# A change to a kernel

A Trainium2 kernel in raw Bass. Each change is traced through the code before it is run; then its result is given, and at the end why.

## The inputs

From the reference program:

~~~python
kernel_name = 'mk_vit_tower_cls_d1_tok_img768_r4_f1ec3d'
~~~

The reference program's inputs, by name, type and shape:

~~~text
x: float32 [64, 3, 96, 96]
cls_tok: float32 [1, 1, 192]
L0_tok_W: float32 [192, 768]
L0_tok_b: float32 [192]
L0_attn_qkv_w: float32 [576, 192]
L0_attn_qkv_b: float32 [576]
L0_attn_ln_g: float32 [192]
L0_attn_ln_b: float32 [192]
L0_ffn_f_know: float32 [128, 192, 128]
L0_ffn_r_know: float32 [128, 128, 192]
L0_ffn_W_fk: float32 [192, 64]
L0_ffn_b_fk: float32 [64]
L0_ffn_W_rk: float32 [192, 64]
L0_ffn_b_rk: float32 [64]
L0_ffn_emb_fk: float32 [128, 64]
L0_ffn_emb_rk: float32 [128, 64]
~~~

## The kernel

This version passes the check below. Parts that the changes do not touch are left out, as marked.

~~~python
import numpy as np
import concourse.bass as bass
from concourse import mybir
from contextlib import ExitStack
F32 = mybir.dt.float32
BF16 = mybir.dt.bfloat16
I32 = mybir.dt.int32
U32 = mybir.dt.uint32
ALU = mybir.AluOpType
ACT = mybir.ActivationFunctionType
AX = mybir.AxisListType
BATCH, CH, IMG, PATCH = 64, 3, 96, 16
HP = IMG // PATCH
TOK = HP * HP + 1
D = 192
DH = D // 2
HEADS, HD = 12, 16
HEADS_PER_QUAD = 4
QUADS = HEADS // HEADS_PER_QUAD
HALVES = 2
# ... lines 21 to 23 left out
G_IMG = 8
GROUPS = BATCH // G_IMG
TILES = G_IMG // 2
SPAN = 64 + TOK
PAD = TOK + 2
SUB = G_IMG // 2 * CH * HP
LINE = PATCH * IMG
VG = 3
VGROUPS = HEADS // VG
VW = HD + 1
EXPERTS, RANK, DS, TOPK = 128, 128, 64, 4
TOKENS = BATCH * TOK
ROWS = 128
# ... lines 37 to 41 left out
BATCHES = ((0, READY[4]), (READY[4], TTILES))
# ... lines 43 to 45 left out
SB = 2
# ... lines 47 to 51 left out
SLOTS = BLOCKS * W
PHASES = ((0, 0), (0, 1), (1, 0), (1, 1))
DEPTH = (4, 2)
CHUNK = 16
def tiles_of(g):
    return list(range(READY[g - 1], READY[g])) if g >= 1 else []
def ring_order():
    uses = [("pixels", 0, u) for u in range(4)]
    uses += [("project", 0, n) for n in range(2)] + [("pixels", 1, u) for u in range(4)]
# ... lines 61 to 70 stand in the diff
def tower(nc, x, cls_tok, tok_w, tok_b, qkv_w, qkv_b, ln_g, ln_b,
          f_know, r_know, w_fk, b_fk, w_rk, b_rk, emb_fk, emb_rk, out):
    ctx = ExitStack()
    with ctx:
        phase = [ctx]
        def sb(name, shape, dt=F32):
            return phase[0].enter_context(nc.sbuf_tensor(name, shape, dt))
        def sem(name):
            return ctx.enter_context(nc.semaphore(name))
        bank = [ctx.enter_context(nc.psum_tensor(f"bank{i}", [128, 512], F32)) for i in range(8)]
        h2_dram = nc.dram_tensor("h2_dram", [PTOK, D], F32, kind="Internal").ap()
        wide_dram = [nc.dram_tensor(f"wide_dram{b}", [SLOTS, D], F32, kind="Internal").ap() for b in range(2)]
        mid_dram = [nc.dram_tensor(f"mid_dram{b}", [SLOTS, RANK], F32, kind="Internal").ap() for b in range(2)]
        ident = sb("ident", [128, 128])
        ones = sb("ones", [128, 128])
        before = sb("before", [128, 128], BF16)
        after = sb("after", [128, 128], BF16)
# ... lines 88 to 91 left out
        r_mat = sb("r_mat", [DH + 1, 2, 2 * EXPERTS])
# ... lines 93 to 111 left out
        qk_scale = sb("qk_scale", [128, 2])
# ... lines 113 to 115 left out
        qkv_nat = sb("qkv_nat", [DH, 6, D])
        qk_brow = sb("qk_brow", [1, 2 * D])
        v_brow = sb("v_brow", [1, D])
        emb = sb("emb", [128, 2, DS])
        emb_sq = sb("emb_sq", [128, 2, DS])
        emb_n2 = sb("emb_n2", [128, 2])
        emb_a = sb("emb_a", [128, 2])
        emb_y = sb("emb_y", [128, 2])
        emb_t = sb("emb_t", [128, 2])
        emb_n1 = sb("emb_n1", [128, 2])
        emb_inv = sb("emb_inv", [128, 2])
        emb_nrm = sb("emb_nrm", [128, 2, DS])
        embT = sb("embT", [DS, 2, EXPERTS])
        wr_nat = sb("wr_nat", [DH, 2, 2, DS])
        wrT = sb("wrT", [DS, 2, D])
        br_col = sb("br_col", [DS, 2])
# ... lines 132 to 147 left out
        x2T = [sb(f"x2T{i}", [DH + 1, 2, ROWS]) for i in range(3)]
# ... lines 149 to 156 left out
        va = sb("va", [128, TILES + 3])
        rr = sb("rr", [128, TILES + 3])
        rt = sb("rt", [128, TILES + 3])
# ... lines 160 to 174 left out
        base_b = sb("base_b", [128, 2 * EXPERTS])
        passed = sb("passed", [128, 2, BLOCKS], BF16)
        srank = sb("srank", [ROWS, 2 * EXPERTS])
        slotf = [sb(f"slotf{i}", [ROWS, 2 * TOPK]) for i in range(2)]
        phase[0] = ExitStack()
# ... lines 180 to 192 stand in the diff
        v_bias = sb("v_bias", [SPAN, D])
        h = sb("h", [SPAN, TILES, D])
# ... lines 195 to 205 stand in the diff
        probs = sb("probs", [SPAN, 2, HEADS, TOK])
        probsT = sb("probsT", [VG * TOK, 2, VGROUPS, SPAN])
        rsum = sb("rsum", [SPAN, HEADS])
        att = sb("att", [SPAN, HEADS, HD])
        h2 = sb("h2", [SPAN, TILES, D])
        phase[0].close()
        phase[0] = ExitStack()
        matrices = sb("matrices", [128, EXPERTS * 256])
# ... lines 214 to 219 stand in the diff
        cls_loaded = sem("cls_loaded")
        pool_step = sem("pool_step")
        consts = sem("consts")
        zeroed = [sem(f"zeroed{i}") for i in range(4)]
        tail_zeroed = sem("tail_zeroed")
        setup_ps = sem("setup_ps")
        setup_ev = sem("setup_ev")
        dve_step = sem("dve_step")
        embn_ready = sem("embn_ready")
        lines_loaded = [sem(f"lines_loaded{s}") for s in range(2)]
        ring_filled = sem("ring_filled")
        ring_emptied = sem("ring_emptied")
        queries_filled = sem("queries_filled")
# ... lines 233 to 238 left out
        emb_y_step = sem("emb_y_step")
# ... lines 240 to 247 left out
        h_ready = sem("h_ready")
        res_ready = sem("res_ready")
        res_used = sem("res_used")
# ... lines 251 to 254 left out
        cat_ready = sem("cat_ready")
        quad_ready = sem("quad_ready")
        v_filled = sem("v_filled")
        v_masked = sem("v_masked")
        scores_done = sem("scores_done")
# ... lines 260 to 266 left out
        stored = sem("stored")
# ... lines 268 to 270 left out
        one_row = sem("one_row")
# ... lines 272 to 286 left out
        f_loaded = sem("f_loaded")
# ... lines 288 to 304 left out
        f_view = f_know.rearrange("n (p j) r -> p n (j r)", j=2)
        r_view = r_know.rearrange("n r d -> r n d")
        @block.sync
        def _(sp):
            sp.sem_inc(stored, 1)
            for p in range(4):
                for r in range(RING):
# ... lines 312 to 341 stand in the diff
                        n = g - groups[0]
                        sp.dma_start(view[:, n * k:(n + 1) * k, :], zeros[:, None, :].to_broadcast([128, k, ZW]))\
                          .then_inc(zeroed[i], 16)
            def store_group(g):
                sp.wait_ge(h2_ready, TILES * (g + 1))
                for a in range(2):
                    rows = h2_dram[bass.ds(g * G_IMG * TOK, G_IMG * TOK), :]
                    view = rows.rearrange("(t a n) d -> n t a d", a=2, n=TOK)
                    sp.dma_start(view[:, :, a, :], h2[64 * a:64 * a + TOK]).then_inc(stored, 16)
            def load_lines(g1):
                for s in range(2):
                    sp.wait_ge(patches_ready, 2 * (g1 - 1) + s + 1)
                    row = g1 * (2 * SUB) + s * SUB
                    sp.dma_start(lines[s][:], lines_view[bass.ds(row, SUB), :]).then_inc(lines_loaded[s], 16)
# ... lines 356 to 358 left out
            def reload(g):
                sp.wait_ge(stored, 32 * (g + 1) + 1)
                if g > 0:
                    sp.wait_ge(h2r_loaded, 16 * g)
# ... lines 363 to 379 stand in the diff
                out_width = (RANK, D)[layer]
                used = sp.value_load(steps_used[0:1, b, layer:layer + 1], min_val=1, max_val=STEPS)
                def load(s, r):
                    rows = src[bass.ds((s * RING + r) * (SB * ROWS), SB * ROWS), :]
                    sp.dma_start(xs[r][:, :, 0:width], rows.rearrange("(k p) d -> p k d", p=ROWS))\
# ... lines 385 to 387 left out
                def store(s, r, copied):
                    sp.wait_ge(y_copied[ph], copied)
# ... lines 390 to 392 left out
                with sp.Fori(0, STEPS - 1) as s, sp.If(s + 1 < used):
                    for r in range(RING):
                        sp.wait_ge(t_filled[ph], s * RING + r + 1)
# ... lines 396 to 399 left out
                for r in range(RING):
                    sp.wait_ge(y_stored[ph][r], used * 16 + 1)
                sp.sem_inc(experts_done[ph], 1)
            sp.wait_ge(plan_ev[0], 4)
            for t in range(*BATCHES[0]):
                sp.wait_ge(scattered[t], 64)
            sp.wait_ge(plan_ev[1], 4)
            expert_rows(0)
            sp.wait_ge(scattered[-1], 64 * (BATCHES[1][1] - BATCHES[1][0]))
            expert_rows(1)
            for n in range(0, EXPERTS, CHUNK):
                dst = matrices[:, n * D:(n + CHUNK) * D].rearrange("p (n k) -> p n k", k=D)
                sp.dma_start(dst, r_view[:, n:n + CHUNK, :]).then_inc(r_loaded, 16)
            for b in range(2):
                for i in range(2):
                    sp.wait_ge(mid_out[i], 64 * len(range(i, BATCHES[b][1], 2)))
# ... lines 416 to 422 left out
        def _(pool):
            step = [0]
            def link(ins):
                step[0] += 1
                ins.then_inc(pool_step, 1)
                pool.wait_ge(pool_step, step[0])
# ... lines 429 to 456 left out
            def regroup(g1, s):
# ... lines 458 to 462 left out
                for half in range(HALVES):
                    w = LINE // HALVES
                    src = lines[s][:, half * w:(half + 1) * w].rearrange("q (r w c) -> q w r c", r=8, c=PATCH)
                    dst = patches[s][:, half].rearrange("q w (r c) -> q w r c", c=PATCH)
                    last = pool.tensor_copy(dst, src)
                last.then_inc(patches_ready, 1)
            def sums(g, k):
# ... lines 470 to 473 left out
                else:
                    pool.wait_ge(ring_emptied, 2 + RING_USE["project", g, 1] + 1)
                    pool.wait_ge(queries_padded, g + 1)
                half = qk_pad[g % 2][64:128, q * n:(q + 1) * n, :]
                if k == 0:
                    pool.wait_ge(patches_ready, 2 * min(g + 2, GROUPS))
                    pool.wait_ge(res_ready, max(g, 1))
                else:
                    pool.wait_ge(cat_ready, 2 * g + 1)
                pool.tensor_tensor(qk_sum[64:128], half[:, :, 0:TOK], half[:, :, 2:PAD], ALU.add).then_inc(sums_ready, 1)
                pool.wait_ge(sums_ready, 2 * g + k + 1)
                pool.tensor_tensor(half[:, :, 1:1 + TOK], half[:, :, 1:1 + TOK], qk_sum[64:128], ALU.add)\
                    .then_inc(cat_ready, 1)
                if k == 1:
                    pool.wait_ge(cat_ready, 2 * g + 2)
            def residual(g):
                pool.wait_ge(h_ready, 2 * (g + 1))
                pool.wait_ge(res_used, g + 1)
                pool.tensor_tensor(h_res[:], h[:], v_bias[:, None, :].to_broadcast([SPAN, TILES, D]),
                                   ALU.add).then_inc(res_ready, 1)
# ... lines 494 to 501 left out
            for s in range(2):
                regroup(0, s)
            head_masks()
            for s in range(2):
                regroup(1, s)
            routing_constants()
            residual(0)
            sums(0, 0)
            sums(0, 1)
            for s in range(2):
                regroup(2, s)
            def scatter_x2(b, t):
                if t == BATCHES[b][0]:
                    pool.wait_ge(zeroed[b], 16 * 3)
# ... lines 516 to 534 left out
            def scatter_mid(b, t):
                pool.wait_ge(mid_ready, t + 1)
                take(pool)
                for e in range(TOPK):
                    pool.indirect_dma_start(mid_dram[b],
                                            bass.IndirectOffsetOnAxis(ap=slots[:, t, TOPK + e:TOPK + e + 1], axis=0),
                                            comb[t % 2][:], None).then_inc(mid_out[t % 2], 16)
            for b, (lo, hi) in enumerate(BATCHES):
                for t in range(lo, hi):
# ... lines 544 to 550 stand in the diff
                for t in range(lo, min(lo + 2, hi)):
                    gather(0, b, t)
                for t in range(lo, hi):
# ... lines 554 to 562 left out
                        take(pool)
                    gather(1, b, t)
        @block.tensor
# ... lines 566 to 572 stand in the diff
            def room():
                if fills[0] >= 4:
                    pe.wait_ge(setup_ev, fills[0] - 3)
                return fill_banks[fills[0]]
# ... lines 577 to 583 left out
            def projection_weights():
                for c in range(6):
                    b = room()
                    for j in range(2):
# ... lines 588 to 593 stand in the diff
                        last = pe.transpose(b[0:DS, (2 * r + j) * DH:(2 * r + j + 1) * DH], wr_nat[:, r, j, :],
                                            ident[0:DH, 0:DH])
# ... lines 596 to 602 stand in the diff
                        pe.matmul(b[:, n:n + 1], w_qkT[:, j, cols], b_col[:, j:j + 1], start=j == 0, stop=False)
                    last = pe.matmul(b[:, n:n + 1], qk_brow[0:1, cols], ones[0:1, 0:1], start=False, stop=True)
                filled(last)
                b = room()
                for j in range(2):
# ... lines 608 to 631 stand in the diff
                for half in range(HALVES):
                    u = RING_USE["pixels", g1, 2 * s + half]
                    pe.wait_ge(ring_emptied, u + 1)
                    cols = bank[u % 2][:, 0:HP * SUB].rearrange("p (k b c y v) -> p k v b c y", k=CH, b=4, c=CH, y=HP)
                    for w in range(HP):
                        last = pe.transpose(cols[:, w % CH, w // CH], patches[s][:, half, w, :], ident[0:SUB, 0:SUB])
                    last.then_inc(ring_filled, 1)
            def embed(g1, j, first):
                f, t = divmod(j, 2)
                if j == 0:
                    pe.wait_ge(ring_emptied, RING_USE["pixels", g1, 3] + 3)
                if t == 0 and not first:
                    pe.wait_ge(xnT_copied, 2 * (g1 - 1) + f + 1)
                    if g1 >= 2:
                        pe.wait_ge(o_read, TILES * (g1 - 2) + 2 + f + 2)
                for kt in range(CH * HALVES):
                    c, half = divmod(kt, HALVES)
                    last = pe.matmul(bank[2 + 3 * f][:, t * D:(t + 1) * D],
                                     pixT[:, half, c, 2 * j:2 * j + 2, :].rearrange("p a n -> p (a n)"),
                                     tok_wT[:, kt, :], start=kt == 0, stop=kt == CH * HALVES - 1)
                if t == 1:
                    last.then_inc(patch_done, 1)
            def turn_xn(g):
                for j in range(TILES):
                    f, t = divmod(j, 2)
                    pe.wait_ge(xn_ready, TILES * g + j + 1)
                    if t == 0 and not (isinstance(g, int) and g == 0):
                        pe.wait_ge(v_masked, 4 * g - 1 + f)
                    for k in range(2):
                        last = pe.transpose(bank[2 + 3 * f][0:DH, k * 256 + t * 128:k * 256 + t * 128 + SPAN],
                                            xn[:, j, k * DH:(k + 1) * DH], ident[0:SPAN, 0:SPAN])
                    if t == 1:
                        last.then_inc(xn_transposed, 1)
            def project(g, n):
# ... lines 666 to 668 left out
                if n < 2:
                    pe.wait_ge(ring_emptied, RING_USE["project", g, n] + 1)
                    dst = bank[RING_USE["project", g, n] % 2]
                else:
                    pe.wait_ge(pT_copied, TILES * g + 1)
                    dst = bank[7]
# ... lines 675 to 677 left out
                last.then_inc(ring_filled if n < 2 else queries_filled, 1)
            def project_values(g, embedding):
                pe.wait_ge(rep_ready, g + 1)
                for m in range(G_IMG):
# ... lines 682 to 684 left out
                    elif t == 0 and embedding:
                        pe.wait_ge(h_ready, 2 * (g + 1) + f + 1)
# ... lines 687 to 730 left out
            def route_transpose(t):
                u = RING_USE["turned", t, 0]
                pe.wait_ge(x2t_ready, t + 1)
                pe.wait_ge(ring_emptied, u + 1)
                src = x2b[:, t, :] if t < BATCHES[0][1] else x2t[t % 3][:]
                for j in range(2):
                    last = pe.transpose(bank[u % 2][0:DH, j * ROWS:(j + 1) * ROWS], src[:, j * DH:(j + 1) * DH], ident[:])
                last.then_inc(ring_filled, 1)
# ... lines 739 to 746 left out
            def ranks(t, mat, done):
                first = t in (BATCHES[0][0], BATCHES[1][0])
# ... lines 749 to 773 left out
            def attention(g):
                more = GROUPS - 1 - g
                ts = tiles_of(g)
# ... lines 777 to 804 left out
                    ranks_after(old[2])
                attend(g, 1)
                turn(g, 3)
# ... lines 808 to 851 stand in the diff
            pe.wait_ge(consts, 4)
            last_tiles, end_tiles = tiles_of(GROUPS - 1), tiles_of(GROUPS)
            for t in end_tiles:
                route_transpose(t)
# ... lines 856 to 865 left out
            pe.wait_ge(o_read, TILES * GROUPS + 1)
            pe.wait_ge(scores_read, TILES * GROUPS + 2)
# ... lines 868 to 908 left out
            for ph in range(4):
                if ph == 0:
                    pe.wait_ge(plan_ev[1], 4)
                    pe.wait_ge(f_loaded, 16 * (EXPERTS // CHUNK))
                if ph == 2:
                    pe.wait_ge(r_loaded, 16 * (EXPERTS // CHUNK))
                experts(ph)
        @block.scalar
        def _(act):
            act.sem_inc(ring_emptied, 2)
# ... lines 919 to 922 left out
            act.wait_ge(consts, 1)
# ... lines 924 to 928 left out
            def pixels(g1):
                for u in range(4):
                    s, half = divmod(u, 2)
                    n = RING_USE["pixels", g1, u]
                    act.wait_ge(ring_filled, n + 1)
                    if u == 0 and not (isinstance(g1, int) and g1 == 0):
                        act.wait_ge(patch_done, 2 * g1)
                    src = bank[n % 2][:, 0:HP * SUB].rearrange("p (k b n) -> p k b n", k=CH, b=4)
                    dst = pixT[:, half, :, s * 4:(s + 1) * 4, 1:TOK]
                    act.activation(dst, src, ACT.Copy).then_inc(ring_emptied, 1)
            def copy_xnT(g):
                for f in range(2):
                    act.wait_ge(xn_transposed, 2 * g + f + 1)
                    src = bank[2 + 3 * f][0:DH, :].rearrange("p (k a n) -> p k a n", k=2, a=4)[:, :, :, 0:TOK]
                    act.activation(xnT[:, :, 4 * f:4 * f + 4, :], src, ACT.Copy).then_inc(xnT_copied, 1)
            def replicate(g):
# ... lines 945 to 960 stand in the diff
                    ins.then_inc(ring_emptied, 1)
            def quads(g):
                act.wait_ge(cat_ready, 2 * g + 1)
# ... lines 964 to 975 left out
            def route_x2(t):
                act.wait_ge(nb2_ready, READY.index(max(r for r in READY if r <= t)) + 1)
                if t < BATCHES[0][1]:
                    dst = x2b[:, t, :]
                else:
                    dst = x2t[t % 3][:]
# ... lines 982 to 985 left out
            def route_T(t):
                u = RING_USE["turned", t, 0]
                act.wait_ge(ring_filled, u + 1)
                act.activation(x2T[t % 3][0:DH].rearrange("p j n -> p (j n)"), bank[u % 2][0:DH, 0:2 * ROWS], ACT.Copy)\
                   .then_inc(ring_emptied, 1)
                act.wait_ge(ring_emptied, u + 3)
                act.sem_inc(x2T_copied, 1)
            def route_logit(t):
# ... lines 994 to 997 left out
                act.activation(logit[t % 3][:].rearrange("p r n -> p (r n)"), bank[u % 2][:, 0:256], ACT.Copy)\
                   .then_inc(ring_emptied, 1)
# ... lines 1000 to 1017 left out
            def attention(g):
                more = GROUPS - 1 - g
                ts = tiles_of(g)
# ... lines 1021 to 1037 left out
                if more > 0:
                    pad(g + 1, 4)
                exps(g, 3)
                if n_old > 2:
# ... lines 1042 to 1065 stand in the diff
            replicate(0)
            quads(0)
            for g in range(GROUPS):
                attention(g)
# ... lines 1070 to 1087 left out
            def experts(ph):
# ... lines 1089 to 1107 left out
                with act.Fori(0, STEPS) as s, act.If(s < used):
                    for r in range(RING):
                        act.wait_ge(t_filled[ph], s * RING + r + 1)
                        src = bank[r % 2][0:kp, :].rearrange("p (k c) -> p k c", k=SB)[:, :, 0:parts * ROWS]
                        dst = xsT[r % 2][0:kp, :].rearrange("p (k c) -> p k c", k=SB)[:, :, 0:parts * ROWS]
# ... lines 1113 to 1120 left out
        def _(dve):
            step = [0]
            def link(ins):
                step[0] += 1
                ins.then_inc(dve_step, 1)
                dve.wait_ge(dve_step, step[0])
            dve.sem_inc(scores_read, 2)
            dve.sem_inc(o_read, 1)
            dve.sem_inc(res_used, 1)
# ... lines 1130 to 1132 left out
            def root_newton(y, a, t, steps, n, i):
                dve.wait_ge(steps, n + 3 * i + 1)
                dve.tensor_tensor(t, y, y, ALU.mult).then_inc(steps, 1)
                dve.wait_ge(steps, n + 3 * i + 2)
                dve.scalar_tensor_tensor(t, t, -0.5, a, ALU.mult, ALU.mult).then_inc(steps, 1)
                dve.wait_ge(steps, n + 3 * i + 3)
                dve.scalar_tensor_tensor(y, t, 1.5, y, ALU.add, ALU.mult).then_inc(steps, 1)
            ROOT = 10
            def inverse_root(y, a, t, steps, n):
                root_guess(y, a, steps)
                for i in range(3):
                    root_newton(y, a, t, steps, n, i)
                dve.wait_ge(steps, n + ROOT)
            dve.wait_ge(consts, 2)
# ... lines 1147 to 1149 left out
            link(dve.tensor_copy(neigh[:], part_b[:, 0:1]))
            for hh in range(HEADS_PER_QUAD):
                dve.tensor_scalar(head_rows[:, hh:hh + 1], part_head[:], float(hh), None, ALU.is_equal)
            link(dve.tensor_scalar(tmp_col[:], neigh[:], 0.0, SCALE * (1 + BETA), ALU.is_equal, ALU.mult))
# ... lines 1154 to 1212 stand in the diff
                    dve.wait_ge(res_ready, g1)
                dve.tensor_tensor(h[:, 2 * f:2 * f + 2, :],
                                  bank[2 + 3 * f][0:SPAN, 0:2 * D].rearrange("p (t d) -> p t d", t=2),
                                  tok_bias[:, None, :].to_broadcast([SPAN, 2, D]), ALU.add).then_inc(h_ready, 1)
                dve.wait_ge(h_ready, 2 * g1 + f + 1)
# ... lines 1218 to 1222 left out
            def factors(g1, g2):
                ts = tiles_of(g2) if g2 is not None else []
# ... lines 1225 to 1251 left out
            def keep_factors(columns):
                _, c1, ts = columns
# ... lines 1254 to 1264 left out
            def values(g, f):
                mask = head_mask[:, None, :, 0:HD].to_broadcast([VG * TOK, 2 * VGROUPS, VG, HD])
                dve.wait_ge(v_filled, 4 * g + f + 1)
# ... lines 1268 to 1271 left out
            def softmax_in(g, j):
                b = bank[4 + 2 * (j % 2)]
                dve.wait_ge(scores_done, TILES * g + j + 1)
                s = b[0:SPAN, 0:HEADS * TOK].rearrange("p (a b) -> p a b", b=TOK)
                dve.tensor_reduce(smax[:, j % 2, :], s, axis=AX.X, op=ALU.max).then_inc(smax_ready, 1)
# ... lines 1277 to 1280 left out
            def finish(g, j):
                dve.wait_ge(pv_done, TILES * g + j + 1)
                o = bank[2 + 3 * (j % 2)][0:SPAN, 0:HEADS * VW].rearrange("p (a b) -> p a b", b=VW)
                dve.reciprocal(rsum[:], o[:, :, HD]).then_inc(fin_step, 1)
                dve.wait_ge(fin_step, TILES * g + j + 1)
                dve.tensor_tensor(att[:], o[:, :, 0:HD], rsum[:, :, None].to_broadcast([SPAN, HEADS, HD]),
                                  ALU.mult).then_inc(o_read, 1)
                dve.wait_ge(o_read, TILES * g + j + 2)
                if j == 0:
                    dve.wait_ge(res_ready, g + 1)
                    dve.wait_ge(stored, 32 * g + 1)
                dve.tensor_tensor(h2[:, j, :], att[:].rearrange("p a b -> p (a b)"), h_res[:, j, :], ALU.add)\
                   .then_inc(h2_ready, 1)
                if j == TILES - 1:
                    dve.wait_ge(h2_ready, TILES * (g + 1))
                    dve.sem_inc(res_used, 1)
            def queries(g):
                dve.wait_ge(queries_filled, g + 1)
                for m in range(2):
                    src = bank[7][64 * m:64 * m + 64, 0:G_IMG * TOK].rearrange("p (i n) -> p i n", n=TOK)
                    for c in range(2):
                        half = slice(64 * c, 64 * c + 64)
                        last = dve.tensor_scalar(qk_pad[g % 2][half, m * G_IMG:(m + 1) * G_IMG, 1:1 + TOK], src,
                                                 qk_scale[half, 0:1], qk_bias[half, m:m + 1], ALU.mult, ALU.add)
                last.then_inc(queries_padded, 1)
# ... lines 1306 to 1313 stand in the diff
                    embedded(g + 1, 1)
                if len(ts) > 2:
                    route_top(ts[2])
                columns = None
# ... lines 1318 to 1328 left out
            def attention(g):
                more = GROUPS - 1 - g
                ts = tiles_of(g)
# ... lines 1332 to 1457 left out
            def slot(b, t, part):
                i = t % 2
                if part == 0:
                    dve.tensor_tensor(srank[:], rank[b][:, t - BATCHES[b][0], :], base_b[:], ALU.add).then_inc(slot_step, 1)
                    dve.wait_ge(slot_step, 2 * t + 1)
                for e in range(part * TOPK, (part + 1) * TOPK):
                    last = dve.scalar_tensor_tensor(
                        pick[:, e, :], iota_n[:], idxf[:, t].rearrange("p r k -> p (r k)")[:, e:e + 1],
                        srank[:, part * EXPERTS:(part + 1) * EXPERTS], ALU.is_equal, ALU.mult,
                        accum_out=slotf[i][:, e:e + 1])
                if part == 1:
# ... lines 1469 to 1489 stand in the diff
                attention(g)
            last_tiles, end_tiles = tiles_of(GROUPS - 1), tiles_of(GROUPS)
            weights(last_tiles)
# ... lines 1493 to 1500 left out
            def combine(layer, t):
# ... lines 1502 to 1505 left out
                for e in range(TOPK):
# ... lines 1507 to 1510 left out
                    else:
                        prev = h2r[:, t, :] if e == 0 else acc[i][:, (e - 1) % 2, 0:width]
                        dst = acc[i][:, e % 2, 0:width]
                        if e == TOPK - 1:
                            dst = (comb[i][:], h2r[:, t, :])[layer]
# ... lines 1516 to 1529 left out
def kernel(**inputs):
# ... lines 1531 to 1534 left out
    for name in _INS:
        a = np.ascontiguousarray(inputs[name])
        arrays[f"in_{name}"] = a
        args.append(nc.dram_tensor(f"in_{name}", a.shape, mybir.dt.from_np(a.dtype), kind="ExternalInput").ap())
# ... lines 1539 to 1542 left out
~~~

## The check

Each version is built for the chip and then run in the instruction-level simulator with its race detector on. The run must end, and the outputs must be finite and agree with the reference within bounds. A version can fail by a data race, a semaphore race, a deadlock, NaN or inf, wrong values, a read of memory that it has not written, or a refusal by the build. The simulator fills memory that was never written with NaN and refuses most reads of bytes that still belong to an earlier tile. The race detector takes semaphore waits and drains, with what follows from them, as order. Queue order serves between TensorE's matmuls and transposes, except in the row-tile case below; on another engine it does not order a compute instruction's write after an earlier compute instruction's read, whatever the distance. It also counts as data races, when nothing orders them, two engines on one PSUM bank and 32-partition quadrant, reads included; two matmuls from different row tiles of one tiling mode into one bank and quadrant; and two Pool instructions in which different Q7 cores both read or both write the same 16 partitions, the cores being counted from each operand's start partition. A wait on an engine's compute instruction covers its earlier compute instructions. Most reads of SBUF or PSUM bytes last written under another tensor's name are refused, padding included.

## Change 1, to the kernel above

~~~diff
--- before.py
+++ after.py
@@ -61,10 +61,12 @@
     for g in range(GROUPS + 1):
         if g + 1 < GROUPS:
             uses += [("project", g + 1, n) for n in range(2)]
-        uses += [("turned", t, 0) for t in tiles_of(g)] + [("logits", t, 0) for t in tiles_of(g)]
+        uses += [("turned", t, 0) for t in tiles_of(g)]
         if g + 2 < GROUPS:
             uses += [("pixels", g + 2, u) for u in range(4)]
+        uses += [("logits", t, 0) for t in tiles_of(g)]
     return {use: n for n, use in enumerate(uses)}
+ZEROED = (3, 3, 4, 4)
 RING_USE = ring_order()
 SLOTTED = {6: [0, 1, 2, 3], 7: [4, 5, 6, 7, 8]}
 SCATTERED = {g: SLOTTED.get(g, []) for g in range(GROUPS - 1)}
@@ -180,13 +182,19 @@
         lines = [sb(f"lines{s}", [SUB, LINE]) for s in range(2)]
         patches = [sb(f"patches{s}", [SUB, HALVES, HP, 128]) for s in range(2)]
         pixT = sb("pixT", [128, HALVES, CH, G_IMG, 64])
+        tok_wT = sb("tok_wT", [128, CH * HALVES, D])
+        tok_bias = sb("tok_bias", [SPAN, D])
         ZW = 832
         zeros = sb("zeros", [128, ZW])
-        head_mask = sb("head_mask", [VG * TOK, VG, VW])
-        tok_wT = sb("tok_wT", [128, CH * HALVES, D])
-        tok_bias = sb("tok_bias", [SPAN, D])
+        qk_pad = [sb("qk_pad0", [128, 2 * QUADS * G_IMG, PAD])]
+        qk_sum = sb("qk_sum", [128, QUADS * G_IMG, TOK])
+        xn = sb("xn", [SPAN, TILES, D])
+        xnT = sb("xnT", [DH, 2, G_IMG, TOK])
+        xnT_rep = sb("xnT_rep", [DH, 2 * G_IMG, VG, TOK])
         w_qkT = sb("w_qkT", [DH, 2, 2 * D])
         w_vT = sb("w_vT", [DH, 2, D])
+        qk_pad.append(sb("qk_pad1", [128, 2 * QUADS * G_IMG, PAD]))
+        head_mask = sb("head_mask", [VG * TOK, VG, VW])
         g_col = sb("g_col", [DH, 2])
         b_col = sb("b_col", [DH, 2])
         qk_bias = sb("qk_bias", [128, 2 * QUADS])
@@ -195,11 +203,6 @@
         h_res = sb("h_res", [SPAN, TILES, D])
         st = sb("st", [SPAN, TILES, 6])
         mv = sb("mv", [SPAN, TILES, 2])
-        xn = sb("xn", [SPAN, TILES, D])
-        xnT = sb("xnT", [DH, 2, G_IMG, TOK])
-        xnT_rep = sb("xnT_rep", [DH, 2 * G_IMG, VG, TOK])
-        qk_pad = [sb(f"qk_pad{i}", [128, 2 * QUADS * G_IMG, PAD]) for i in range(2)]
-        qk_sum = sb("qk_sum", [128, QUADS * G_IMG, TOK])
         k_quad = sb("k_quad", [128, QUADS * G_IMG, HEADS_PER_QUAD, TOK])
         vals = sb("vals", [VG * TOK, G_IMG, VGROUPS, VG, VW])
         smax = sb("smax", [SPAN, 2, HEADS])
@@ -214,6 +217,8 @@
         phase[0].close()
         phase[0] = ctx
         w_loaded = sem("w_loaded")
+        bias_loaded = sem("bias_loaded")
+        qkv_loaded = sem("qkv_loaded")
         tok_loaded = sem("tok_loaded")
         weights_ready = sem("weights_ready")
         cleared = sem("cleared")
@@ -312,30 +317,28 @@
                     sp.sem_inc(y_stored[p][r], 1)
             sp.dma_start(lines[0][:], lines_view[0:SUB, :]).then_inc(lines_loaded[0], 16)
             sp.dma_start(lines[1][:], lines_view[SUB:2 * SUB, :]).then_inc(lines_loaded[1], 16)
-            n = 0
             sp.dma_start(tok_nat[:], tok_w.rearrange("(c p) k -> p c k", p=DH)).then_inc(tok_loaded, 16)
+            sp.dma_start(tok_bias[:], tok_b.partition_broadcast(SPAN)).then_inc(bias_loaded, 16)
+            sp.dma_start(qkv_nat[:], qkv_w.rearrange("(c p) k -> p c k", p=DH)).then_inc(qkv_loaded, 16)
+            sp.wait_ge(bias_loaded, 16)
+            for a in range(2):
+                sp.dma_start(tok_bias[64 * a:64 * a + 1, :], cls_tok[0]).then_inc(cls_loaded, 16)
             for dst, src in (
-                    (qkv_nat[:], qkv_w.rearrange("(c p) k -> p c k", p=DH)),
-                    (tok_bias[:], tok_b.partition_broadcast(SPAN)),
+                    (qk_brow[:], qkv_b[0:2 * D].rearrange("(o n) -> o n", o=1)),
+                    (v_brow[:], qkv_b[2 * D:3 * D].rearrange("(o n) -> o n", o=1)),
                     (g_col[:], ln_g.rearrange("(j p) -> p j", p=DH)),
                     (b_col[:], ln_b.rearrange("(j p) -> p j", p=DH)),
-                    (qk_brow[:], qkv_b[0:2 * D].rearrange("(o n) -> o n", o=1)),
-                    (v_brow[:], qkv_b[2 * D:3 * D].rearrange("(o n) -> o n", o=1)),
-                    (emb[:, 0, :], emb_fk), (emb[:, 1, :], emb_rk),
                     (wr_nat[:, 0], w_fk.rearrange("(j p) k -> p j k", p=DH)),
                     (wr_nat[:, 1], w_rk.rearrange("(j p) k -> p j k", p=DH)),
+                    (emb[:, 0, :], emb_fk), (emb[:, 1, :], emb_rk),
                     (br_col[:, 0:1], b_fk.rearrange("(p o) -> p o", o=1)),
                     (br_col[:, 1:2], b_rk.rearrange("(p o) -> p o", o=1))):
                 sp.dma_start(dst, src, allow_slow_non_contiguous=True).then_inc(w_loaded, 16)
-                n += 1
-            sp.wait_ge(w_loaded, 16 * n)
-            for a in range(2):
-                sp.dma_start(tok_bias[64 * a:64 * a + 1, :], cls_tok[0]).then_inc(cls_loaded, 16)
             sp.wait_ge(consts, 1)
             sp.dma_start(h2_dram[TOKENS:PTOK, :], zeros[0:PTOK - TOKENS, 0:D]).then_inc(tail_zeroed, 16)
             def zero_slots(g):
                 for i, dram, width, groups in ((0, wide_dram[0], D, range(0, 3)), (1, wide_dram[1], D, range(3, 6)),
-                                               (2, mid_dram[0], RANK, range(GROUPS)), (3, mid_dram[1], RANK, range(GROUPS))):
+                                               (2, mid_dram[0], RANK, range(0, 4)), (3, mid_dram[1], RANK, range(2, 6))):
                     if g in groups:
                         k = SLOTS * width // 128 // ZW // len(groups)
                         view = dram.rearrange("(p r) d -> p (r d)", p=128).rearrange("p (k z) -> p k z", z=ZW)
@@ -363,17 +366,31 @@
                 lo, hi = READY[g], READY[g + 1]
                 sp.dma_start(h2r[:, lo:hi, :], h2_tiles[:, lo:hi, :]).then_inc(h2r_loaded, 16)
             sp.wait_ge(tail_zeroed, 16)
+            def load_f(chunks):
+                for n in chunks:
+                    dst = matrices[0:DH, n * CHUNK * 256:(n + 1) * CHUNK * 256].rearrange("p (n k) -> p n k", k=256)
+                    sp.dma_start(dst, f_view[:, n * CHUNK:(n + 1) * CHUNK, :]).then_inc(f_loaded, 16)
             for g in range(GROUPS):
                 if g + 3 < GROUPS:
                     load_lines(g + 3)
                 zero_slots(g)
+                if g == GROUPS - 2:
+                    sp.wait_ge(h_ready, 2 * GROUPS)
+                    sp.wait_ge(ring_emptied, 2 + RING_USE["pixels", GROUPS - 1, 3] + 1)
+                    load_f(range(0, 2))
+                if g == GROUPS - 1:
+                    for i in range(4):
+                        sp.wait_ge(zeroed[i], 16 * ZEROED[i])
+                    sp.wait_ge(scores_done, TILES * (GROUPS - 1))
+                    sp.wait_ge(cat_ready, 2 * GROUPS)
+                    sp.wait_ge(queries_filled, GROUPS)
+                    sp.wait_ge(v_filled, 4 * GROUPS)
+                    load_f(range(2, 4))
                 store_group(g)
                 reload(g)
-            for i in range(4):
-                sp.wait_ge(zeroed[i], 16 * (3 if i < 2 else GROUPS))
-            for n in range(0, EXPERTS, CHUNK):
-                dst = matrices[0:DH, n * 256:(n + CHUNK) * 256].rearrange("p (n k) -> p n k", k=256)
-                sp.dma_start(dst, f_view[:, n:n + CHUNK, :]).then_inc(f_loaded, 16)
+            sp.wait_ge(res_used, GROUPS + 1)
+            sp.wait_ge(stored, 32 * GROUPS + 1)
+            load_f(range(4, EXPERTS // CHUNK))
             def expert_rows(ph):
                 layer, b = PHASES[ph]
                 src, width = ((wide_dram[b], D), (mid_dram[b], RANK))[layer]
@@ -544,7 +561,7 @@
                     if t not in sum(SCATTERED.values(), []):
                         scatter_x2(b, t)
             for i in (2, 3):
-                pool.wait_ge(zeroed[i], 16 * GROUPS)
+                pool.wait_ge(zeroed[i], 16 * ZEROED[i])
             for b, (lo, hi) in enumerate(BATCHES):
                 pool.wait_ge(experts_done[b], 1)
                 take(pool)
@@ -566,7 +583,7 @@
         def _(pe):
             pe.sem_inc(p_transposed, 2)
             fills = [0]
-            fill_banks = [bank[(3, 4, 6, 7)[n % 4]] for n in range(15)] + [bank[7], bank[0], bank[1]]
+            fill_banks = [bank[(3, 4, 6, 7)[n % 4]] for n in range(15)] + [bank[3]] * 3
             def filled(ins):
                 fills[0] += 1
                 ins.then_inc(setup_ps, 1)
@@ -588,6 +605,7 @@
                         last = pe.transpose(b[0:DH, j * DH:(j + 1) * DH], qkv_nat[:, c, j * DH:(j + 1) * DH],
                                             ident[0:DH, 0:DH])
                     filled(last)
+            def router_weights():
                 b = room()
                 for r in range(2):
                     for j in range(2):
@@ -596,7 +614,7 @@
                 filled(last)
             def projection_biases():
                 b = room()
-                pe.wait_ge(setup_ev, 13)
+                pe.wait_ge(setup_ev, 12)
                 for n in range(QUADS):
                     cols = slice(n * 128, (n + 1) * 128)
                     for j in range(2):
@@ -608,24 +626,22 @@
                     pe.matmul(b[0:SPAN, 0:D], b_col[:, j:j + 1].to_broadcast([DH, SPAN]), w_vT[:, j, :],
                               start=j == 0, stop=False)
                 filled(pe.matmul(b[0:SPAN, 0:D], ones[0:1, 0:SPAN], v_brow[:], start=False, stop=True))
-            def router():
+            def router(part):
+                pe.wait_ge(setup_ev, 15 + part)
                 b = room()
-                pe.wait_ge(embn_ready, 1)
-                for r in range(2):
-                    last = pe.transpose(b[0:DS, r * 128:(r + 1) * 128], emb_nrm[:, r, :], ident[:])
-                filled(last)
-                pe.wait_ge(ring_emptied, 2 + 4)
-                b = room()
-                pe.wait_ge(setup_ev, 16)
-                for r in range(2):
-                    for j in range(2):
-                        last = pe.matmul(b[0:DH, j * 256 + r * 128:j * 256 + (r + 1) * 128],
-                                         wrT[:, r, j * DH:(j + 1) * DH], embT[:, r, :], start=True, stop=True)
-                filled(last)
-                b = room()
-                for r in range(2):
-                    last = pe.matmul(b[:, r * 128:(r + 1) * 128], br_col[:, r:r + 1].to_broadcast([DS, 128]),
-                                     embT[:, r, :], start=True, stop=True)
+                if part == 0:
+                    pe.wait_ge(embn_ready, 1)
+                    for r in range(2):
+                        last = pe.transpose(b[0:DS, r * 128:(r + 1) * 128], emb_nrm[:, r, :], ident[:])
+                elif part == 1:
+                    for r in range(2):
+                        for j in range(2):
+                            last = pe.matmul(b[0:DH, j * 256 + r * 128:j * 256 + (r + 1) * 128],
+                                             wrT[:, r, j * DH:(j + 1) * DH], embT[:, r, :], start=True, stop=True)
+                else:
+                    for r in range(2):
+                        last = pe.matmul(b[:, r * 128:(r + 1) * 128], br_col[:, r:r + 1].to_broadcast([DS, 128]),
+                                         embT[:, r, :], start=True, stop=True)
                 filled(last)
             def to_pixels(g1, s):
                 pe.wait_ge(patches_ready, 2 * g1 + s + 1)
@@ -808,44 +824,49 @@
                 if planned:
                     plan(0, 0)
                 attend(g, 2)
-                for t in ts:
-                    route_transpose(t)
                 if more > 0:
                     project(g + 1, 2)
                 if planned:
                     plan(0, 1)
                 attend(g, 3)
                 for t in ts:
+                    route_transpose(t)
+                if more > 1:
+                    for s in range(2):
+                        to_pixels(g + 2, s)
+                for t in ts:
                     route_logits(t)
                 if planned:
                     plan(0, 2)
                 if more > 1:
-                    for s in range(2):
-                        to_pixels(g + 2, s)
                     for j in range(TILES):
                         embed(g + 2, j, False)
                 if more > 0:
                     project_values(g + 1, more > 1)
             pe.wait_ge(consts, 2)
+            for s in range(2):
+                to_pixels(0, s)
             pe.wait_ge(tok_loaded, 16)
             token_weights()
-            pe.wait_ge(w_loaded, 16 * 12)
+            for j in (0, 1):
+                embed(0, j, True)
+            pe.wait_ge(qkv_loaded, 16)
             projection_weights()
-            for s in range(2):
-                to_pixels(0, s)
+            for j in (2, 3):
+                embed(0, j, True)
+            pe.wait_ge(w_loaded, 16 * 10)
             projection_biases()
-            for j in range(TILES):
-                embed(0, j, True)
-            router()
+            router_weights()
+            turn_xn(0)
             pe.wait_ge(weights_ready, 1)
-            pe.wait_ge(setup_ev, 18)
-            turn_xn(0)
             for n in range(QUADS):
                 project(0, n)
             for s in range(2):
                 to_pixels(1, s)
             for j in range(TILES):
                 embed(1, j, False)
+                if j < 3:
+                    router(j)
             project_values(0, True)
             for g in range(GROUPS):
                 attention(g)
@@ -945,16 +966,18 @@
                 act.wait_ge(xnT_copied, 2 * (g + 1))
                 act.activation(xnT_rep[:], xnT[:].rearrange("p k (i o) n -> p (k i) o n", o=1)
                                .to_broadcast([DH, 2 * G_IMG, VG, TOK]), ACT.Copy).then_inc(rep_ready, 1)
-            def pad(g, m):
+            def pad(g, m, copies=(0, 1)):
                 n = RING_USE["project", g, (5 - m) // 2]
                 q = m // QUADS
-                if m % 2 == 1:
+                if m % 2 == 1 and copies[0] == 0:
                     act.wait_ge(ring_filled, n + 1)
                 src = bank[n % 2][64 * (m % 2):64 * (m % 2) + 64, 0:G_IMG * TOK].rearrange("p (i n) -> p i n", n=TOK)
-                for c in range(2):
+                for c in copies:
                     half = slice(64 * c, 64 * c + 64)
                     ins = act.activation(qk_pad[g % 2][half, m * G_IMG:(m + 1) * G_IMG, 1:1 + TOK], src, ACT.Identity,
                                          bias=qk_bias[half, m:m + 1], scale=qk_scale[half, q:q + 1])
+                if copies[-1] == 0:
+                    return
                 if m == 3:
                     ins.then_inc(keys_padded, 1)
                 elif m % 2 == 0:
@@ -1042,24 +1065,25 @@
                     route_rank(old[2])
                 copy_pT(g, 2)
                 if more > 0:
-                    pad(g + 1, 3)
+                    pad(g + 1, 3, (0,))
                 copy_pT(g, 3)
                 if more > 0:
+                    pad(g + 1, 3, (1,))
                     pad(g + 1, 2)
                 for t in ts:
                     route_T(t)
+                if more > 1:
+                    pixels(g + 2)
                 for t in ts:
                     route_logit(t)
-                if more > 1:
-                    pixels(g + 2)
                 if more > 0:
                     replicate(g + 1)
                     quads(g + 1)
                 for t in ts:
                     route_exp(t)
             pixels(0)
+            copy_xnT(0)
             act.wait_ge(weights_ready, 1)
-            copy_xnT(0)
             for m in (5, 4, 3, 2):
                 pad(0, m)
             pixels(1)
@@ -1154,59 +1178,72 @@
             link(dve.scalar_tensor_tensor(qk_scale[:, 0:1], neigh[:], -SCALE * BETA, tmp_col[:], ALU.mult, ALU.add))
             link(dve.memset(qk_scale[:, 1:2], 1.0))
             fills = [0]
-            fill_banks = [bank[(3, 4, 6, 7)[n % 4]] for n in range(15)] + [bank[7], bank[0], bank[1]]
+            fill_banks = [bank[(3, 4, 6, 7)[n % 4]] for n in range(15)] + [bank[3]] * 3
             def got():
                 fills[0] += 1
                 dve.wait_ge(setup_ps, fills[0])
                 return fill_banks[fills[0] - 1]
+            for b in (va, rr, rt):
+                dve.memset(b[:], 1.0)
             for kt in range(CH * HALVES):
                 b = got()
                 dve.tensor_copy(tok_wT[:, kt, :], b[:, 0:D]).then_inc(setup_ev, 1)
-            for c in range(6):
+            def projections():
+                for c in range(6):
+                    b = got()
+                    for j in range(2):
+                        dst = w_qkT[:, j, c * DH:(c + 1) * DH] if c < 4 else w_vT[:, j, (c - 4) * DH:(c - 3) * DH]
+                        last = dve.tensor_copy(dst, b[0:DH, j * DH:(j + 1) * DH])
+                    last.then_inc(setup_ev, 1)
+            def biases():
                 b = got()
+                for c in range(2):
+                    for parity in range(2):
+                        last = dve.tensor_copy(qk_bias[64 * c:64 * c + 64, parity:2 * QUADS:2],
+                                               b[64 * parity:64 * parity + 64, 0:QUADS])
+                link(last)
+                for q in range(2):
+                    n = slice(q * QUADS, (q + 1) * QUADS)
+                    last = dve.tensor_scalar(qk_bias[:, n], qk_bias[:, n], qk_scale[:, q:q + 1], None, ALU.mult)
+                last.then_inc(setup_ev, 1)
+                b = got()
+                dve.tensor_copy(v_bias[:], b[0:SPAN, 0:D]).then_inc(setup_ev, 1)
                 for j in range(2):
-                    dst = w_qkT[:, j, c * DH:(c + 1) * DH] if c < 4 else w_vT[:, j, (c - 4) * DH:(c - 3) * DH]
-                    last = dve.tensor_copy(dst, b[0:DH, j * DH:(j + 1) * DH])
-                last.then_inc(setup_ev, 1)
-            b = got()
-            dve.tensor_copy(wrT[:].rearrange("p r d -> p (r d)"), b[0:DS, 0:2 * D]).then_inc(setup_ev, 1)
-            dve.wait_ge(w_loaded, 16 * 12)
-            link(dve.tensor_tensor(emb_sq[:], emb[:], emb[:], ALU.mult))
-            link(dve.tensor_reduce(emb_n2[:], emb_sq[:], axis=AX.X, op=ALU.add))
-            link(dve.tensor_scalar(emb_a[:], emb_n2[:], 1e-30, None, ALU.max))
-            inverse_root(emb_y[:], emb_a[:], emb_t[:], emb_y_step, 0)
-            link(dve.tensor_tensor(emb_n1[:], emb_n2[:], emb_y[:], ALU.mult))
-            link(dve.tensor_scalar(emb_n1[:], emb_n1[:], 1e-8, None, ALU.add))
-            link(dve.reciprocal(emb_inv[:], emb_n1[:]))
-            dve.tensor_tensor(emb_nrm[:], emb[:], emb_inv[:, :, None].to_broadcast([128, 2, DS]), ALU.mult)\
-               .then_inc(embn_ready, 1)
-            b = got()
-            for c in range(2):
-                for parity in range(2):
-                    last = dve.tensor_copy(qk_bias[64 * c:64 * c + 64, parity:2 * QUADS:2],
-                                           b[64 * parity:64 * parity + 64, 0:QUADS])
-            link(last)
-            for q in range(2):
-                n = slice(q * QUADS, (q + 1) * QUADS)
-                last = dve.tensor_scalar(qk_bias[:, n], qk_bias[:, n], qk_scale[:, q:q + 1], None, ALU.mult)
-            last.then_inc(setup_ev, 1)
-            b = got()
-            dve.tensor_copy(v_bias[:], b[0:SPAN, 0:D]).then_inc(setup_ev, 1)
-            for j in range(2):
-                dve.tensor_scalar(w_qkT[:, j, :], w_qkT[:, j, :], g_col[:, j:j + 1], None, ALU.mult)
-                dve.tensor_scalar(w_vT[:, j, :], w_vT[:, j, :], g_col[:, j:j + 1], None, ALU.mult)
-            dve.wait_ge(consts, 3)
-            for m in range(G_IMG):
-                dve.tensor_copy(vals[:, m, :, :, HD:VW],
-                                head_mask[:, None, :, HD:VW].to_broadcast([VG * TOK, VGROUPS, VG, 1]))
-            dve.wait_ge(setup_ev, 15)
-            for b in (va, rr, rt):
-                dve.memset(b[:], 1.0)
-            for b, v in ((bank[3], 1.0), (bank[4], 0.0), (bank[6], 0.0)):
-                last = dve.memset(b[:], v)
-            last.then_inc(weights_ready, 1)
-            dve.wait_ge(cls_loaded, 32)
-            dve.wait_ge(weights_ready, 1)
+                    dve.tensor_scalar(w_qkT[:, j, :], w_qkT[:, j, :], g_col[:, j:j + 1], None, ALU.mult)
+                    dve.tensor_scalar(w_vT[:, j, :], w_vT[:, j, :], g_col[:, j:j + 1], None, ALU.mult)
+                b = got()
+                dve.tensor_copy(wrT[:].rearrange("p r d -> p (r d)"), b[0:DS, 0:2 * D]).then_inc(setup_ev, 1)
+                dve.wait_ge(setup_ev, 15)
+                for b in (bank[4], bank[6]):
+                    last = dve.memset(b[:], 0.0)
+                last.then_inc(weights_ready, 1)
+                dve.wait_ge(weights_ready, 1)
+            def embeddings():
+                link(dve.tensor_tensor(emb_sq[:], emb[:], emb[:], ALU.mult))
+                link(dve.tensor_reduce(emb_n2[:], emb_sq[:], axis=AX.X, op=ALU.add))
+                link(dve.tensor_scalar(emb_a[:], emb_n2[:], 1e-30, None, ALU.max))
+                inverse_root(emb_y[:], emb_a[:], emb_t[:], emb_y_step, 0)
+                link(dve.tensor_tensor(emb_n1[:], emb_n2[:], emb_y[:], ALU.mult))
+                link(dve.tensor_scalar(emb_n1[:], emb_n1[:], 1e-8, None, ALU.add))
+                link(dve.reciprocal(emb_inv[:], emb_n1[:]))
+                dve.tensor_tensor(emb_nrm[:], emb[:], emb_inv[:, :, None].to_broadcast([128, 2, DS]), ALU.mult)\
+                   .then_inc(embn_ready, 1)
+            def ones_columns():
+                dve.wait_ge(consts, 3)
+                for m in range(G_IMG):
+                    dve.tensor_copy(vals[:, m, :, :, HD:VW],
+                                    head_mask[:, None, :, HD:VW].to_broadcast([VG * TOK, VGROUPS, VG, 1]))
+                for i in range(3):
+                    last = dve.memset(x2T[i][DH:DH + 1, 0, :], 1.0)
+                last.then_inc(one_row, 1)
+            def router(part):
+                b = got()
+                if part == 0:
+                    dve.tensor_copy(embT[:].rearrange("p r d -> p (r d)"), b[0:DS, 0:256]).then_inc(setup_ev, 1)
+                elif part == 1:
+                    dve.tensor_copy(r_mat[0:DH].rearrange("p j n -> p (j n)"), b[0:DH, 0:512]).then_inc(setup_ev, 1)
+                else:
+                    dve.tensor_copy(r_mat[DH:DH + 1, 0, :], b[DH:DH + 1, 0:256]).then_inc(setup_ev, 1)
             def embedded(g1, f):
                 dve.wait_ge(patch_done, 2 * g1 + f + 1)
                 if f == 0 and not (isinstance(g1, int) and g1 == 0):
@@ -1306,8 +1343,13 @@
             def prepare(g, embedding, ts):
                 if ts:
                     route_top(ts[0])
+                if g == 0:
+                    router(0)
+                    router(1)
                 if embedding:
                     embedded(g + 1, 0)
+                if g == 0:
+                    router(2)
                 if len(ts) > 1:
                     route_top(ts[1])
                 if embedding:
@@ -1469,21 +1511,18 @@
                     last.then_inc(slot_step, 1)
                     dve.wait_ge(slot_step, 2 * t + 2)
                     dve.tensor_copy(slots[:, t, :], slotf[i][:]).then_inc(slot_ready, 1)
+            projections()
+            dve.wait_ge(cls_loaded, 32)
             embedded(0, 0)
             embedded(0, 1)
-            b = got()
-            dve.tensor_copy(embT[:].rearrange("p r d -> p (r d)"), b[0:DS, 0:256]).then_inc(setup_ev, 1)
             columns = factors(0, None)
             for i in range(3):
                 newton(columns)
             normalise(0)
-            b = got()
-            dve.tensor_copy(r_mat[0:DH].rearrange("p j n -> p (j n)"), b[0:DH, 0:512]).then_inc(setup_ev, 1)
-            b = got()
-            dve.tensor_copy(r_mat[DH:DH + 1, 0, :], b[DH:DH + 1, 0:256]).then_inc(setup_ev, 1)
-            for i in range(3):
-                last = dve.memset(x2T[i][DH:DH + 1, 0, :], 1.0)
-            last.then_inc(one_row, 1)
+            dve.wait_ge(w_loaded, 16 * 10)
+            biases()
+            ones_columns()
+            embeddings()
             queries(0)
             prepare(0, True, [])
             for g in range(GROUPS):
~~~

### Trace

1. The diff, hunk by hunk.
 - Ring order: `pixels` uses now come before `logits`. `ZEROED = (3, 3, 4, 4)` is new.
 - SBUF layout: `tok_wT`, `tok_bias`, `zeros`, `qk_pad`, `qk_sum`, `xn`, `xnT`, `xnT_rep`, `head_mask` move within the overlay that `matrices` reuses.
 - Semaphores: `bias_loaded` and `qkv_loaded`.
 - SP: setup loads are reordered, `w_loaded` now totals 10 loads, the mid zeroing takes 4 groups each, and `load_f` is split over g = 6, g = 7 and afterwards.
 - Pool: waits `16 * ZEROED[i]`.
 - PE: `fill_banks` ends in bank 3 three times, `router_weights` is split out, `router(part)` is interleaved with `embed(1, j)`, pixels and embeds start earlier, `turn_xn(0)` precedes the `weights_ready` wait.
 - ACT: `pad(..., copies)`, pixels before logits, `copy_xnT(0)` before `weights_ready`.
 - DVE: setup becomes functions. `projections()` and `embedded(0, f)` now run before `biases()`. The bank 3 memset is gone.

2. Overlay bytes. Each `load_f` chunk is 16·256·4 = 16384 bytes.
 - `lines` ends at 12288, `patches` at 24576, `pixT` at 36864, `tok_wT` at 41472, `tok_bias` at 42240, `zeros` at 45568, `qk_pad0` at 53056, `qk_sum` at 56608, `xn` at 59680, `xnT` at 62048, `xnT_rep` at 69152.
 - Chunks 0 and 1 end at 32768: lines, patches and part of pixT. At g = 6, `sp.wait_ge(h_ready, 2 * GROUPS)` means embed(7) has been read out, and that embed needed pixels(7), which needed regroup(7). These are closed.

3. Chunks 2 and 3 end at 65536. Is `qk_pad0` still in use at g = 7? Group 7 uses `qk_pad[1]`; group 6 is covered by `scores_done` ≥ 28. `qk_sum` is closed by `cat_ready` ≥ 16, `xn` by `queries_filled` ≥ 8, `xnT` and `xnT_rep` by `v_filled` ≥ 32, and `zeros` by the four `zeroed` waits plus the earlier `tail_zeroed`. The counts agree: ranges 0–2, 3–5, 0–3 and 2–5 give 3, 3, 4, 4.

4. Chunks 4 to 7: `res_used` starts at 1 and gains 1 per group in `finish`, so 9 means finish(7, 3) is done, after all pv work. `stored` ≥ 257 closes the h2 reads.

5. Ring order. PE goes turned, pixels, logits in `attention`; ACT goes `route_T`, `pixels`, `route_logit`. Both match the table. At the start, pixels(0) uses 0–3, project(0) uses 4–5, pixels(1) uses 6–9, as issued. The old bank 0/1 router fills left the ring together with their special wait.

6. `pad(g + 1, 3, (0,))` waits `ring_filled`, writes half 0 and returns; `(1,)` writes half 1 and increments `keys_padded`. The bank is freed by m = 2 only. Nothing is lost there.

7. Fill counts. PE: 6 token, 6 projection, 2 bias, 1 `router_weights`, 3 router = 18. DVE: 6, 6, 2, 1, 3 in the same order. Fill 12 is bank 3, 13 bank 4, 14 bank 6; the embeds use banks 2 and 5. `router(0)` waits `setup_ev` 15 and `embn_ready`; `embeddings()` runs before `queries(0)`.
 Could the interleaving lock up? DVE `router(1)` needs fill 17, issued after embed(1,1); `embedded(1, 0)` then needs `patch_done` 3, which embed(1,1) gives; `router(2)` needs fill 18 after embed(1,2). The chain moves.

8. Loads. `w_loaded` receives ten increments of 16 and both waits ask for 160. `cls_loaded` is posted after SP waits `bias_loaded`, so `embedded(0, 0)` has all of `tok_bias`. `project(0, n)` follows `weights_ready`, whose increment sits on a DVE memset after the `g_col` scaling; the wait covers the engine's earlier instructions.

9. Moved writes: `v_bias`. The writer is in `biases()`: `dve.tensor_copy(v_bias[:], b[0:SPAN, 0:D]).then_inc(setup_ev, 1)`. The reader is Pool's `residual(g)`:
 `pool.wait_ge(h_ready, 2 * (g + 1))`, `pool.wait_ge(res_used, g + 1)`, then `pool.tensor_tensor(h_res[:], h[:], v_bias[:, None, :]...)`.
 For g = 0 the waits are `h_ready` ≥ 2 and `res_used` ≥ 1.
 - `res_used` gets its 1 from `dve.sem_inc(res_used, 1)` at the top of the DVE stream.
 - `h_ready` gets 1 each from `embedded(0, 0)` and `embedded(0, 1)`.
 Before the change the copy to `v_bias` stood ahead of `embedded(0, 0)`, so `h_ready` = 2 covered it. Now the DVE order is `projections()`, `embedded(0, 0)`, `embedded(0, 1)`, `factors`, three `newton`, `normalise(0)`, the wait on `w_loaded`, `biases()`. The copy comes after both increments.

10. Is there another order from that copy to Pool? Pool runs `regroup(0, s)`, `head_masks()`, `regroup(1, s)`, `routing_constants()`, `residual(0)`. The printed part of `regroup` shows no wait on `setup_ev` or `weights_ready`; its hidden lines, 458 to 462, and the bodies of the two constant helpers are not shown, and nothing in the diff adds a wait to them. `sums(0, 0)`, which could follow `weights_ready` through the pads, comes after `residual(0)`. The Trainium skill's overview states that engines run in parallel and synchronize only through semaphores, so DVE queue position orders nothing for Pool.

11. Consequence. The DVE write and the Pool read of `v_bias` ([101, 192], all bytes) are unordered. At `h_ready` = 2, DVE still has the Newton chain and `normalise(0)` ahead of the copy, so Pool can read `v_bias` before it is written. If Pool is late the values are right, but the pair is still unordered. For g ≥ 1 the read is ordered, since `h_ready` ≥ 4 comes from `embedded(1, 1)`, later in the DVE stream.

12. Remaining places. `x2T` and `va`, `rr`, `rt` memsets move earlier; the declarations around them are partly hidden, and no printed line shows them sharing bytes with setup tensors. Bank 3 loses its 1.0 fill; its later readers beyond the three router fills are hidden, so nothing is concluded.

13. Weighing: the `v_bias` pair is unordered on every schedule by the printed lines, and it falls in group 0. The read of unwritten bytes is one possible face of it and depends on Pool's timing. The forecast is a data race on `v_bias` between DVE's copy in `biases()` and Pool's `residual(0)`.

Verdict before the run: it fails with a data race (chance of passing: 8 in 100).

### Result

The version failed with a data race.

~~~text
RaceCondition: Single-core race (core 0)
READ(tok_wT) without proper synchronization with prior op WRITE(tok_wT) which is DVE instruction #17, but this READ is only synchronized with DVE instructions through #16.
Prior Instruction I-6345 : DVE TensorCopy wait:S[setup_ps]>=3 out=[dt.float32@tok_wT_set+384:[[1152, 128], [1, 192]]] in=[dt.float32@bank6_set:[[512, 128], [1, 192]]]  update:S[setup_ev]++1
Current Instruction I-2288 :  PE Matmult out=[dt.float32@bank2_set:[[512, 128], [1, 192]]] in=[dt.float32@tok_wT_set+384:[[1152, 128], [1, 192]], dt.float32@pixT_set+512:[[3072, 128], [1, 128]]] start_tensor_calc=False stop_tensor_calc=False tile_size=(128, 128) tile_position=(0, 0) 
~~~

## Trying a fix

The message pairs DVE's third `tok_wT` copy (`setup_ps` >= 3, offset 384 = 2·192, instruction #17) with PE's `kt` = 2 matmul of `embed(0, 0, True)`; PE has order only through #16. At the sixth token fill, `room()` sees `fills[0]` = 5 and waits `setup_ev` >= 2. That covers two copies, while `embed` reads six. Moving `embed(0, j, True)` ahead of `projection_biases()` lost its `setup_ev` >= 13 cover. PE needs six before its first embed; a wait after `token_weights()` serves all four and keeps the early embed. Steps 9 to 11 name the same slip on `v_bias`. Pool needs `weights_ready` before `residual(0)`: its increment follows the `v_bias` copy in DVE's stream, and later residuals inherit that order.

~~~diff
--- before.py
+++ after.py
@@ -523,4 +523,5 @@
                 regroup(1, s)
             routing_constants()
+            pool.wait_ge(weights_ready, 1)
             residual(0)
             sums(0, 0)
@@ -849,4 +850,5 @@
             pe.wait_ge(tok_loaded, 16)
             token_weights()
+            pe.wait_ge(setup_ev, 6)
             for j in (0, 1):
                 embed(0, j, True)
~~~

Six `setup_ev` increments are exactly the token copies, and DVE makes them before `projections()`, so PE cannot lock there. `weights_ready` orders the `v_bias` copy before Pool's read; the printed DVE and PE lines leading to it need no `residual(0)`. No space is added. The remaining risk is a fault hidden behind the first: bank 3 without its 1.0 fill, or a left-out line that relied on the old setup order. Chance of passing: 77 in 100.

The patched version passed the check.

The pass confirms that the two waits suffice and bring no lock; neither was run alone, and the patched version was not run on a chip. It cures the `tok_wT` fault and keeps the early `embed`. It adds some order beyond need: the kt = 0 matmul waits for all six copies, and `residual(0)` waits past the `v_bias` copy for the weight scaling, the `wrT` copy and the two bank memsets. So Pool does not need `weights_ready` itself: by the printed DVE lines the 14th `setup_ev` increment is the `v_bias` copy's own, and a wait for 14 would order that read too.

## Why change 1 failed

A wait orders the increments up to its count and the engine's earlier compute instructions, not the increments past that count. The waits in `room()` free banks for reuse; they do not say that the newest copies are done. That agrees with the Trainium skill's overview: engines run in parallel and synchronize only through semaphores. In the earlier kernel `projection_weights()` and `projection_biases()` stood between the copies and the first `embed`, and the waits of either covered all six. So the loss came from moving `embed` 0 and 1 ahead of both; `embed` 2 and 3 still follow `projection_weights()`, whose last `room()` waits for `setup_ev` >= 8. A chip too could read bytes of `tok_wT` that a copy has not yet written; no run on a chip is shown.

The trace in hindsight. The outcome was reached by another cause: the message names `tok_wT`, not `v_bias`. Step 1 noted "pixels and embeds start earlier", but no step asked who orders the `tok_wT` copies before those embeds; step 7 checked only fill counts, banks and lock-up.

Step 13 is false where "The forecast is a data race on `v_bias`" names the race of the run.

The `v_bias` fault of steps 9 to 11 is likely real, though no message names it. Those steps rested partly on left-out Pool lines, as step 10 said. The patched version closes it with `pool.wait_ge(weights_ready, 1)` before `residual(0)`; no run tested that line alone, so its need is not proven.

To carry over. When a consumer is moved ahead of other setup work, list the waits that stood between it and its producers, and recount what the remaining waits cover: a bank-recycling wait with four banks leaves the last four fills' copies uncovered.
